# A change to a kernel

A Trainium2 kernel in raw Bass for eight cores. Each change is traced through the code before it is run; then its result is given, and at the end why.

## The inputs

From the reference program:

~~~python
kernel_name = 'mk_macaron_d1_jaxref_r4_f9b17d'
~~~

The reference program's inputs, by name, type and shape, before any split over the cores:

~~~text
L0_attn_x: float32 [4, 512, 512]
L0_attn_Wq: float32 [2048, 512]
L0_attn_Wk: float32 [2048, 512]
L0_attn_Wv: float32 [2048, 512]
L0_attn_Wa: float32 [2048, 512]
L0_attn_ba: float32 [2048]
L0_attn_Wb: float32 [16, 512]
L0_attn_bb: float32 [16]
L0_attn_qconv_w: float32 [2048, 4]
L0_attn_qconv_b: float32 [2048]
L0_attn_kconv_w: float32 [2048, 4]
L0_attn_kconv_b: float32 [2048]
L0_attn_vconv_w: float32 [2048, 4]
L0_attn_vconv_b: float32 [2048]
L0_attn_Wg: float32 [2048, 512]
L0_attn_Wo: float32 [512, 2048]
L0_attn_ln_w: float32 [128]
L0_attn_ln_b: float32 [128]
L0_ffn_lut: float32 [16]
L0_ffn_gate_idx: int32 [1376, 512]
L0_ffn_up_idx: int32 [1376, 512]
L0_ffn_down_idx: int32 [512, 1376]
~~~

## The kernel

This version passes the check below. Parts that the changes do not touch are left out, as marked.

~~~python
from contextlib import ExitStack
import concourse.bass as bass
from concourse import mybir
F32 = mybir.dt.float32
F32R = mybir.dt.float32r
BF16 = mybir.dt.bfloat16
I32 = mybir.dt.int32
U8 = mybir.dt.uint8
U16 = mybir.dt.uint16
ALU = mybir.AluOpType
ACT = mybir.ActivationFunctionType
CORES = 8
P = 128
B, T, HID = 4, 512, 512
H, D, K = 16, 128, 4
N = H
INTER, LUT = 1376, 16
KH = HID // P
OT = (INTER + P - 1) // P
OLAST = INTER - (OT - 1) * P
TT = T // P
EPS = 1e-5
TL = T * B // CORES
TO = TL // P
SUP, BLK = 32, 8
NB = SUP // BLK
NSUP = T // SUP
QSUP = (T - TL) // SUP
def rows(o):
    return P if o < OT - 1 else OLAST
GU_AT = [2 * KH * P * o for o in range(OT)]
GU = sum(2 * KH * rows(o) for o in range(OT))
WD = OT * HID
def mid(ap, axis, n):
    a = ap.unsqueeze(axis)
    shape = list(a.shape)
    shape[axis] = n
    return a.broadcast_to(shape)
def after(eng, sem, n):
    if n > 0:
        eng.wait_ge(sem, n)
class Space:
    def __init__(self, nc, ctx, tag):
        self.nc, self.ctx, self.tag = nc, ctx, tag
    def sb(self, name, shape, dt=F32):
        return self.ctx.enter_context(self.nc.sbuf_tensor(f"{self.tag}_{name}", shape, dt))
    def ps(self, name, n=1, shape=(P, 512), dt=F32):
        t = [self.ctx.enter_context(self.nc.psum_tensor(f"{self.tag}_{name}{j}", list(shape), dt)) for j in range(n)]
        return t if n > 1 else t[0]
    def sem(self, name):
        return self.ctx.enter_context(self.nc.semaphore(f"{self.tag}_{name}"))
    def sems(self, name, n):
        return [self.sem(f"{name}{j}") for j in range(n)]
def identity_step(pool, ident, sem):
    pool.memset(ident[:, :], 0.0).then_inc(sem, 1)
    pool.wait_ge(sem, 1)
    pool.affine_select(out=ident[:, :], in_=ident[:, :], compare_op=ALU.not_equal, fill=1.0, base=0,
                       pattern=[[-1, P]], channel_multiplier=1).then_inc(sem, 1)
def row_stats(dve, x, n, st, mv, ve, stats):
    for t in range(n):
        dve.bn_stats(st[:, t, :], x[:, t, :]).then_inc(stats, 1)
    dve.wait_ge(stats, n)
    for t in range(n):
        dve.bn_aggr(mv[:, t, :], st[:, t, :]).then_inc(stats, 1)
    dve.wait_ge(stats, 2 * n)
    dve.tensor_scalar(ve[:, :], mv[:, :, 1], EPS, None, ALU.add).then_inc(stats, 1)
def row_norm(dve, x, n, mv, rstd, xn, xn_done):
    for t in range(n):
        dve.tensor_scalar(xn[:, t, :], x[:, t, :], mv[:, t, 0:1], rstd[:, t:t + 1], ALU.subtract, ALU.mult)\
           .then_inc(xn_done, 1)
BASE, BYTE = 129.0, 128.0
DROP = ((0.25, BASE - 0.375), (0.5, BASE - 0.25))
SHIFTS = [shift for _, shift in DROP] + [-BASE * BYTE]
ACT_CAND = 3
def quantised_ffn(nc, xt, ident, x, lut, idx_d, gu_d, wd_d, W, w, w_in):
    with ExitStack() as ctx:
        s_ = Space(nc, ctx, "f1")
        PIECE = 2 * KH * P
        WP = (WD + PIECE - 1) // PIECE
        PIECES = OT + WP
# ... lines 81 to 121 left out
        FIRST = LUT // 2 - ACT_CAND
        STEP = FIRST + 3
        def bits_of(p, i):
            if i == 0:
                pair = po23 if p % 2 and p <= OT else bits
            else:
                pair = po01 if p <= OT else pgu
            return pair[:, 0:width(p)].bitcast(I32)
        def mask_of(p, bit):
            i, byte = {3: (0, 1), 2: (0, 0), 1: (1, 0)}[bit]
            return bits_of(p, i).bitcast(U8)[:, byte::4]
        def buffer_free(eng, p):
            if p >= 2:
                eng.wait_ge(stored[p % 2], 16 * (p // 2))
                if p - 2 < OT:
                    eng.wait_ge(up_done, p - 1)
                else:
                    eng.wait_ge(o_done, TT * (p - 1 - OT))
        def width(p):
            return 2 * KH * rows(p) if p < OT else min(PIECE, WD - (p - OT) * PIECE)
        def start(p):
            return GU_AT[p] if p < OT else GU + (p - OT) * PIECE
        def weight(p, mat, k):
            m = rows(p)
            return lev[p % 2][:, 0, (mat * KH + k) * m:(mat * KH + k + 1) * m]
# ... lines 147 to 149 left out
            def load_idx(p):
                after(sp, bit_done, p - 1)
                after(sp, upper_done, 2 * (p - 1))
                sp.dma_start(idx[p % 2][:, 0:width(p)], idx_d[:, start(p):start(p) + width(p)]).then_inc(idx_in[p % 2], 16)
# ... lines 154 to 170 left out
        def _(pool):
            identity_step(pool, ident, consts_done)
            pool.memset(half[:, :], -0.5).then_inc(consts_done, 1)
            for i, v in enumerate(SHIFTS):
                pool.memset(shift[:, i:i + 1], v).then_inc(consts_done, 1)
            pool.wait_ge(consts_done, 3 + len(SHIFTS))
            pool.wait_ge(stats, 2 * TT + 1)
            pool.tensor_tensor(rstd[:, :], ve[:, :], half[:, :], ALU.pow).then_inc(rstd_done, 1)
# ... lines 179 to 207 left out
        def _(act):
            def shifted(out, src, scale, by):
                b = SHIFTS.index(by)
                return act.activation(out, src, ACT.Identity, bias=shift[:, b:b + 1], scale=scale)
            def drop_bits(p):
                u, w = p % 2, width(p)
                act.wait_ge(idx_in[u], 16 * (p // 2 + 1))
                after(act, mask_done, 2 * p)
                for i, (scale, by) in enumerate(DROP):
                    shifted(upper[i][:, 0:w], idx[u][:, 0:w], scale, by).then_inc(upper_done, 1)
            def spread_bits(p, i):
                if p == 0:
                    act.wait_ge(tp_free, KH)
                if i:
                    after(act, look, STEP * p)
                    if p > OT:
                        act.wait_ge(h_done, OT)
                else:
                    after(act, look, STEP * (p - (1 if p > OT else 2)) + FIRST + 2)
                act.wait_ge(upper_done, 2 * p + i + 1)
                shifted(bits_of(p, i), upper[i][:, 0:width(p)], BYTE, -BASE * BYTE).then_inc(mask_done, 1)
            def candidates(p):
                u, w = p % 2, width(p)
                act.wait_ge(bit_done, p + 1)
                buffer_free(act, p)
                for j in range(FIRST, LUT // 2):
                    words = lev[u][:, j, 0:w].bitcast(U16)
                    for h in range(2):
                        act.activation(words[:, h::2], m0[u][:, 0:w], ACT.Identity, bias=half_of[:, j, 0, h:h + 1],
                                       scale=less[:, j, h:h + 1]).then_inc(cand_done, 1)
            def silu(o):
                m = rows(o)
                act.wait_ge(gate_done, o + 1)
                after(act, h_done, o)
                act.activation(sil[0:m, :], pg[0:m, :], ACT.Silu).then_inc(sil_done, 1)
            act.wait_ge(consts_done, 3 + len(SHIFTS))
            act.wait_ge(tab_done, 3)
            for p in range(PIECES):
# ... lines 246 to 251 left out
                if p == 0:
                    for k in range(KH):
                        act.wait_ge(tp_done, k + 1)
                        act.activation(xnT[:, k, :], po[k][:, :], ACT.Copy).then_inc(tp_free, 1)
                if p == 0 or p > OT:
                    spread_bits(p, 0)
                spread_bits(p, 1)
        @block.vector
        def _(dve):
            def bit0(p):
                u, w = p % 2, width(p)
                dve.wait_ge(idx_in[u], 16 * (p // 2 + 1))
                if p >= 2:
                    dve.wait_ge(look, STEP * (p - 2) + FIRST)
                    dve.wait_ge(cand_done, 2 * ACT_CAND * (p - 1))
                dve.tensor_scalar(m0[u][:, 0:w], idx[u][:, 0:w], 31, 31, ALU.logical_shift_left, ALU.arith_shift_right)\
                   .then_inc(bit_done, 1)
            def first_levels(p):
                u, w = p % 2, width(p)
                after(dve, look, STEP * p)
                buffer_free(dve, p)
                dve.wait_ge(bit_done, p + 1)
                for j in range(FIRST):
                    dve.tensor_scalar(lev[u][:, j, 0:w].bitcast(I32), m0[u][:, 0:w], lutx[:, j:j + 1],
                                      lut_sb[:, 2 * j:2 * j + 1].bitcast(I32), ALU.bitwise_and, ALU.bitwise_xor).then_inc(look, 1)
            def select(p):
                u, w = p % 2, width(p)
                n = STEP * p + FIRST
                dve.wait_ge(cand_done, 2 * ACT_CAND * (p + 1))
                for bit in (3, 2, 1):
                    c = 1 << (bit - 1)
                    dve.wait_ge(mask_done, 2 * p + (2 if bit == 1 else 1))
                    dve.wait_ge(look, n)
                    dve.copy_predicated(lev[u][:, 0:c, 0:w], mid(mask_of(p, bit), 1, c), lev[u][:, c:2 * c, 0:w]).then_inc(look, 1)
                    n += 1
            def hidden(o):
                m = rows(o)
                dve.wait_ge(sil_done, o + 1)
                dve.wait_ge(up_done, o + 1)
                dve.tensor_tensor(hT[0:m, o, :], sil[0:m, :], pu[0:m, :], ALU.mult).then_inc(h_done, 1)
# ... lines 292 to 312 left out
            for t in range(TT):
                dve.wait_ge(o_done, TT * (WP - 1) + t + 1)
                dve.scalar_tensor_tensor(xt[:, t, :], po[t][:, :], 0.5, xt[:, t, :], ALU.mult, ALU.add).then_inc(y_done, 1)
MATS = "kvqag"
BACK = K // 2 * 2
def projections(nc, xt, ident, w, w_in, x1, live, k_d, v_d, a_d, q_d, g_d, b_d, gk_d, gq_d, W, cw_d, ba, Wb, bb):
    with ExitStack() as ctx:
        s_ = Space(nc, ctx, "pr")
        HC = 4
        M = len(MATS)
# ... lines 323 to 332 left out
        RY, RP = 4, 6
# ... lines 334 to 338 left out
        FT, QT, BT = T // P, TL // P, P // BLK
# ... lines 340 to 363 left out
        UNITS = [(h, m) for h in range(H) for m in MATS]
        NCONV, NSIG = 3, 2
        def cols(m):
            return {"q": (T - TL - BACK, T), "g": (T - TL, T)}.get(m, (0, T))
        def conv_no(n):
            return UNITS[n][0] * NCONV + MATS.index(UNITS[n][1])
        def sig_no(n):
            return UNITS[n][0] * NSIG + MATS.index(UNITS[n][1]) - NCONV
        def res_of(h, m):
            return res[m][h // HC % 2][:, :, h % HC, :]
        def conv_of(n):
            yt = y[conv_no(n) % RY]
            src = yt[:, BACK:BACK + TL] if UNITS[n][1] == "q" else yt[:, :]
            return src.rearrange("p (c t) -> p c t", t=SUP)
# ... lines 378 to 483 left out
        def _(act):
            def load_w(h):
                after(act, wl_done, M * (h - 1))
                act.dma_start(w[h % 2][:, :, :, :], W[h]).then_inc(w_in[h % 2], 16)
            def split_w(n):
                h, i = UNITS[n][0], n % M
                act.wait_ge(w_in[h % 2], 16 * (h // 2 + 1))
                after(act, proj_done, n - 2 * M + 1)
                act.activation(wh[h % 2][:, i, :, :], w[h % 2][:, i, :, :], ACT.Copy).then_inc(wh_done, 1)
            for n in range(M):
                split_w(n)
            for k in range(KH):
                act.wait_ge(tp_done, k + 1)
                act.activation(xh[:, k, :], tp[k % 2][:, :], ACT.Copy).then_inc(xh_done, 1)
                act.activation(xnT[:, k, :], tp[k % 2][:, :], ACT.Copy).then_inc(tp_free, 1)
            act.wait_ge(b_mm, 1)
            act.wait_ge(par_in, 16 * 5)
            act.activation(be[:, 1, :], tp[0][0:H, :], ACT.Sigmoid, bias=bbc[:, 0:1]).then_inc(b_sig, 1)
            def gate(n):
                act.wait_ge(conv_done, conv_no(n) + 1)
                act.activation(res_of(*UNITS[n]), conv_of(n), ACT.Sigmoid).then_inc(gate_done, 1)
            for n, (h, m) in enumerate(UNITS):
# ... lines 506 to 526 left out
                if m == "a":
                    act.wait_ge(silu_done, conv_no(M * h) + 1)
                    after(act, gram_mm, h - 1)
                    act.activation(kc[h % 2][:, :].rearrange("p (c t) -> p c t", t=SUP), res_of(h, "k"), ACT.Copy).then_inc(kc_done, 1)
                if n == 0:
                    act.wait_ge(nbT_mm, 1)
                    act.activation(nbT[:, :, :].rearrange("p f n -> p (f n)"), tp[1][:, 0:FT * N], ACT.Copy).then_inc(nbT_done, 1)
                if h < H - 1:
                    split_w(n + M)
# ... lines 536 to 549 left out
            def silu(n):
                dve.wait_ge(gate_done, conv_no(n) + 1)
                r = res_of(*UNITS[n])
                dve.tensor_tensor(r, r, conv_of(n), ALU.mult).then_inc(silu_done, 1)
            def cut(h):
                dve.wait_ge(gram_mm, h + 1)
                if h == 0:
                    dve.wait_ge(same_done, 3)
                after(dve, gram_done, h)
                own = same[:, :, :].rearrange("p b t -> p (b t)")
                dve.tensor_tensor(gm[:, 0:FT, :], tp[0][:, :].rearrange("p (f t) -> p f t", t=P), mid(own, 1, FT), ALU.mult).then_inc(gram_cut, 1)
                dve.tensor_tensor(gm[:, FT:, :], tp[1][:, 0:QT * P].rearrange("p (f t) -> p f t", t=P), mid(own, 1, QT), ALU.mult).then_inc(gram_cut, 1)
            def blocks_of(h):
                dve.wait_ge(gram_cut, 2 * h + 2)
                for out, chunks in ((gk[:, 0:FT - QT + 1, h, :], gm[:, 0:FT - QT + 1, :]), (gk[:, FT - 1:, h, :], gm[:, FT:FT + 1, :]),
                                    (gq[:, :, h, :], gm[:, FT - 1::QT, :])):
                    ins = dve.tensor_reduce(out, chunks.rearrange("p f (b t) -> p f t b", t=BLK), mybir.AxisListType.X, ALU.add)
                ins.then_inc(gram_done, 1)
# ... lines 568 to 593 left out
def scan(nc, k_d, v_d, a_d, q_d, b_d, gk_d, gq_d, o, al_d):
    with ExitStack() as ctx:
        s_ = Space(nc, ctx, "sc")
        GR = 2
        HG = N // GR
        HEADS = [slice(g * HG, (g + 1) * HG) for g in range(GR)]
        TILE = P // SUP
        TG = HG // TILE
        CB = HG * BLK
# ... lines 603 to 609 left out
        DE = two("DE", [P, NB, N, BLK])
        suf = two("suf", [P, NB + 1, N])
        HB = BLK // 2
        Gr = s_.sb("Gr", [P, BLK - 1, NB, N, BLK])
        KN = two("KN", [P, 2, NB, N, HB, HB])
        KF = two("KF", [P, NB, N, HB, HB])
# ... lines 616 to 620 left out
        zt = two("zt", [P, 2, HG, SUP])
        W = two("W", [P, NB - 1, HG, BLK])
        WF = two("WF", [P, HG, SUP])
        wS = two("wS", [CB, D])
        wF = two("wF", [P, TG, D])
        X = [s_.sb(f"X{g}", [CB, NB - 1, 2, HG * (SUP - BLK)]) for g in range(GR)]
        kx = s_.sb("kx", [P, NB, N, BLK])
        XF = [s_.sb(f"XF{g}", [P, TG, 2, TILE * SUP]) for g in range(GR)]
        kS = two("kS", [P, GR * TG, D])
        S = two("S", [P, HG, D])
        aT = s_.sb("aT", [N, D])
        Ab = s_.sb("Ab", [P, N, D])
        ident = s_.sb("ident", [P, P])
        busy = s_.sb("busy", [P, 512], BF16)
        mask = s_.sb("mask", [CB, HG])
        mask_t = s_.sb("mask_t", [P, TILE])
        pU = s_.ps("pU")
        pZ = s_.ps("pZ", GR)
        pC = s_.ps("pC", GR)
        pX = s_.ps("pX")
        pT = s_.ps("pT")
        pW = s_.ps("pW")
        sem, sems = s_.sem, s_.sems
        consts, cleared = sem("consts"), sem("cleared")
        CONSTS, CLEARED = 8, 13
        in_done, v_in, gq_in = sems("in_done", 2), sems("v_in", 2), sems("gq_in", 2)
        g_in = sem("g_in")
        kb_done, r_done, dp_step, de_done = (sem(x) for x in ("kb_done", "r_done", "dp_step", "de_done"))
        f_done, n_step = sem("f_done"), sem("n_step")
        x_mm, x_out, kx_done = (sem(x) for x in ("x_mm", "x_out", "kx_done"))
        t_mm, t_out, al_st, al_ld = (sem(x) for x in ("t_mm", "t_out", "al_st", "al_ld"))
        dq_done = sem("dq_done")
        z_mm, w_mm, w_out, c_mm, u_mm = (sems(x, GR) for x in ("z_mm", "w_mm", "w_out", "c_mm", "u_mm"))
        chain, w_done, wf_done, zf, z_add = (sems(x, GR) for x in ("chain", "w_done", "wf_done", "zf", "z_add"))
        r_out = sems("r_out", GR)
        s_dec, s_sum, os_done = (sems(x, GR) for x in ("s_dec", "s_sum", "os_done"))
        om_done, o_step = sem("om_done"), sem("o_step")
        block = ctx.enter_context(nc.Block())
        def is_q(c):
            return c >= QSUP
        def nq(c):
            return max(0, c - QSUP)
        def loads(c):
            return 16 * sum(4 if is_q(i) else 3 for i in range(c % 2, c + 1, 2))
        def blocks(ap):
            return ap.rearrange("p n (j t) -> p j n t", j=NB)
        CH = 9
        CHAIN = NB * CH
        DP = BLK + NB
        XS = GR * (NB - 1)
        XALL = XS + GR
        ROWS, SUMS = TILE, 2
        WFS = 2
        LAST = NSUP - 1
# ... lines 675 to 677 left out
        def x_no(c, p):
            return p if c == 0 else XS + XALL * (c - 1) + p + min(p // 2, GR)
        def xf_no(c, g):
            return x_no(c + 1, 2 * g + 1) + 1
        def pc(g, c, j):
            c, rem = (c, SUP - (j + 1) * BLK) if j < NB - 1 else (c + 1, SUP)
            w = (1 + is_q(c)) * HG * rem
            return pC[g][:, 0:w].rearrange("p (i n t) -> p i n t", i=1 + is_q(c), n=HG)
        def incoming(g, c, j):
            return pc(g, c, j - 1) if j else pc(g, c - 1, NB - 1)
        def solved(g, c, j):
            return incoming(g, c, j)[:, 0, :, 0:BLK]
        def u_bank(g, b):
            return pZ[g] if b else pU
        def zbank(g):
            return pZ[g][:, :].rearrange("p (i n t) -> p i n t", i=2, t=SUP)
        FILL_START, FILL_CROSS = 8, 3
        FILLS, FILLQ = (4, 4, 4, 4, 4, 4, 2, 8), (3, 3, 3, 3, 3, 3, 2, 6)
        UPDATES = {6: [(0, i) for i in range(TILE)], 0: [(1, i) for i in range(TILE)]}
        def updates(c, p):
            of = c if p >= XS else c - 1
            return [(of, i, r_) for i, r_ in UPDATES.get(p, ()) if 0 <= of < LAST - 1]
        def keys(eng, c):
            u = c % 2
            eng.wait_ge(in_done[u], loads(c))
            if c >= 2:
                eng.wait_ge(x_mm, x_no(c - 2, XS - 1) + 1)
                if c >= 3:
                    eng.wait_ge(x_mm, xf_no(c - 3, GR - 1) + 1)
                for g in range(GR):
                    after(eng, z_mm[g], c - 2)
            eng.tensor_tensor(kbq[u][:, 0, :, :], k[u][:, :, :], b[u][:, 1, :, :], ALU.mult).then_inc(kb_done, 1)
        @block.sync
        def _(sp):
# ... lines 712 to 728 left out
            def load_grams(c):
                after(sp, f_done, c)
                after(sp, n_step, 12 * (c - 1) + 6)
                for j in range(NB):
                    src = gk_d[c:c + 1, j, 1:].rearrange("c t n s -> c t (n s)").broadcast_to([P, BLK - 1, N * BLK])
                    sp.dma_start(Gr[:, :, j, :, :].rearrange("p t n s -> p t (n s)"), src).then_inc(g_in, 16)
            def load_values(c):
                u = c % 2
                if c >= 2:
                    for g in range(GR):
                        sp.wait_ge(chain[g], CHAIN * (c - 1))
                    after(sp, om_done, BLK * nq(c - 1))
                sp.dma_start(r[u][:, :, :], v_d[:, c]).then_inc(v_in[u], 16)
            def load_queries(c):
                u = c % 2
                after(sp, o_step, BLK * nq(c - 1))
                sp.dma_start(Gq[u][:, :, :, :, :], gq_d[c - QSUP:c - QSUP + 1].broadcast_to([P, NB, BLK, N, BLK])).then_inc(gq_in[u], 16)
# ... lines 746 to 764 left out
        def _(pool):
# ... lines 766 to 782 left out
            def decays(c):
                u = c % 2
                if c >= 2:
                    for g in range(GR):
                        pool.wait_ge(wf_done[g], WFS * (c - 1))
                        pool.wait_ge(zf[g], NB * (c - 1))
                        if is_q(c - 2):
                            pool.wait_ge(os_done[g], NB * nq(c - 1))
                    pool.wait_ge(t_mm, al_no(c - 2) + 1)
                after(pool, de_done, c)
# ... lines 793 to 809 left out
            def solve_rows(c):
# ... lines 811 to 813 left out
                if c >= 2:
                    for g in range(GR):
                        pool.wait_ge(chain[g], CHAIN * (c - 1))
                n = 12 * c
                dec = Dp[:, :, :, :, :].rearrange("p j n s t -> p (j n) s t")
# ... lines 819 to 831 left out
                pool.wait_ge(n_step, n + 8)
                pool.tensor_tensor(f[:, :, 8:14:5], f[:, :, 8:14:5], pq[:, :, 0:2], ALU.add).then_inc(n_step, 1)
                pool.tensor_tensor(f[:, :, 12:13], f[:, :, 12:13], pq[:, :, 2:3], ALU.add).then_inc(n_step, 1)
                pool.wait_ge(n_step, n + 10)
                pool.tensor_tensor(pq[:, :, 2:3], f[:, :, 13:14], f[:, :, 4:5], ALU.mult).then_inc(n_step, 1)
                pool.wait_ge(n_step, n + 11)
                pool.tensor_tensor(f[:, :, 12:13], f[:, :, 12:13], pq[:, :, 2:3], ALU.add).then_inc(n_step, 1)
            def q_pairs(c):
                u = c % 2
                pool.wait_ge(gq_in[u], 16 * (nq(c) // 2 + 1))
                for s in range(BLK):
                    f = Gq[u][:, :, s, :, s:]
                    pool.tensor_tensor(f, f, Dp[:, :, :, s, s + 1:], ALU.mult).then_inc(dq_done, 1)
            def o_mult(c):
                u = c % 2
                pool.wait_ge(dq_done, BLK * nq(c + 1))
                for lo, hi in ((0, NB),) if c < LAST else ((0, NB - 1), (NB - 1, NB)):
                    for g in range(GR):
                        pool.wait_ge(r_out[g], NB * nq(c) + hi)
                    for s in range(BLK):
                        f = Gq[u][:, lo:hi, s, :, s:]
                        e = blocks(r[u][:, :, :])[:, lo:hi, :, s:s + 1]
                        ins = pool.tensor_tensor(f, f, e.broadcast_to([P, hi - lo, N, BLK - s]), ALU.mult)
                        if hi == NB:
                            ins.then_inc(om_done, 1)
            def state_decay(c, g):
                pool.wait_ge(al_ld, 16 * (c + 1))
                pool.wait_ge(z_mm[g], c + 1)
                after(pool, s_sum[g], SUMS * c)
                pool.tensor_tensor(S[g][:, :, :], S[g][:, :, :], Ab[:, HEADS[g], :], ALU.mult).then_inc(s_dec[g], 1)
# ... lines 862 to 880 left out
        def _(pe):
            def turn(no, srcs):
                after(pe, t_out, no)
                for i, src in enumerate(srcs):
                    rows_ = src.shape[1]
                    last = pe.transpose(pT[0:rows_, i * D:(i + 1) * D], src, ident[:, :])
                last.then_inc(t_mm, 1)
            def tiles(t, first):
                return [t[:, first + TILE * i:first + TILE * (i + 1), :].rearrange("p n t -> p (n t)") for i in range(TG)]
            def k_tiles(c, g):
                pe.wait_ge(in_done[c % 2], loads(c))
                turn(kt_no(c, g), tiles(k[c % 2], g * HG))
            def decay_rows(c):
                pe.wait_ge(dp_step, DP * (c + 1))
                turn(al_no(c), [suf[c % 2][:, 0, :]])
            def cross(c, j, g):
                u, rem = c % 2, SUP - (j + 1) * BLK
                if j == 0 and g == 0:
                    pe.wait_ge(kx_done, c + 1)
                    pe.wait_ge(kb_done, c + 1)
                    pe.wait_ge(in_done[u], loads(c))
                after(pe, x_out, x_no(c, GR * j + g))
                for i in range(1 + is_q(c)):
                    last = pe.matmul(pX[0:CB, i * HG * rem:(i + 1) * HG * rem], kx[:, j, HEADS[g], :].rearrange("p n t -> p (n t)"),
                                     kbq[u][:, i, HEADS[g], (j + 1) * BLK:], start=True, stop=True)
                last.then_inc(x_mm, 1)
            def cross_super(c, g):
                Q = 1 + is_q(c + 1)
                after(pe, x_out, xf_no(c, g))
                for t in range(TG):
                    hs = slice(g * HG + t * TILE, g * HG + (t + 1) * TILE)
                    for i in range(Q):
                        at = (t * Q + i) * P
                        last = pe.matmul(pX[:, at:at + P], k[c % 2][:, hs, :].rearrange("p n t -> p (n t)"),
                                         kbq[(c + 1) % 2][:, i, hs, :], start=True, stop=True)
                last.then_inc(x_mm, 1)
            def z_start(c, g):
                u = c % 2
                pe.wait_ge(kb_done, c + 1)
                pe.wait_ge(in_done[u], loads(c))
                for i in range(GR):
                    after(pe, s_sum[i], SUMS * (c - 1))
                if c >= 2:
                    pe.wait_ge(zf[g], NB * (c - 1))
                for n in range(HG):
                    last = pe.matmul(zbank(g)[:, 0:1 + is_q(c), n, :], S[g][:, n, :],
                                     kbq[u][:, 0:1 + is_q(c), g * HG + n, :], start=True, stop=True)
                last.then_inc(z_mm[g], 1)
            def turn_w(c, g, j):
                n = NB * c + j
                pe.wait_ge(w_done[g], (NB - 1) * c + j + 1)
                pe.wait_ge(zf[g], n + 1)
                if is_q(c):
                    pe.wait_ge(os_done[g], NB * nq(c) + j + 1)
                    pe.wait_ge(r_out[g], NB * nq(c) + j + 1)
                pe.transpose(pC[g][0:CB, 0:D], W[g][:, j, :, :].rearrange("p n t -> p (n t)"), ident[:, :]).then_inc(w_mm[g], 1)
            def correct(c, g, j):
                pe.wait_ge(x_out, x_no(c, GR * j + g) + 1)
                pe.wait_ge(w_out[g], (NB - 1) * c + j + 1)
                w = (1 + is_q(c)) * HG * (SUP - (j + 1) * BLK)
                pe.matmul(pC[g][:, 0:w], wS[g][:, :], X[g][:, j, :, :].rearrange("p i x -> p (i x)")[:, 0:w],
                          start=True, stop=True).then_inc(c_mm[g], 1)
            def correct_super(c, g):
                Q = 1 + is_q(c + 1)
                pe.wait_ge(wf_done[g], WFS * (c + 1))
                turn(wf_no(c, g), tiles(WF[g], 0))
                if is_q(c):
                    pe.wait_ge(os_done[g], NB * nq(c + 1))
                    pe.wait_ge(r_out[g], NB * nq(c + 1))
                pe.wait_ge(x_out, xf_no(c, g) + 1)
                pe.wait_ge(t_out, wf_no(c, g) + 1)
                for t in range(TG):
                    last = pe.matmul(pc(g, c, NB - 1)[:, :, t * TILE:(t + 1) * TILE, :], wF[g][:, t, :], XF[g][:, t, 0:Q, :],
                                     start=True, stop=True)
                last.then_inc(c_mm[g], 1)
            def update(c, g, i):
                if i >= 2:
                    pe.wait_ge(u_mm[g], ROWS * c + i - 1)
                elif i:
                    pe.wait_ge(zf[g], NB * (c + 1))
                elif g:
                    pe.wait_ge(s_sum[0], SUMS * c + 1)
                else:
                    after(pe, s_sum[1], SUMS * c - 1)
                at, half = slice(SUP * i, SUP * (i + 1)), u_bank(g, i % 2)[:, i // 2 * TG * D:]
                for t in range(TG):
                    last = pe.matmul(half[:, t * D:(t + 1) * D], kS[c % 2][at, g * TG + t, :], wF[g][at, t, :], start=True, stop=True)
                last.then_inc(u_mm[g], 1)
            def stay_busy(n):
                for _ in range(n):
                    pe.matmul(pW[:, :], busy[:, 0:P], busy[:, :], start=True, stop=True)
            pe.wait_ge(consts, CONSTS)
            pe.wait_ge(cleared, CLEARED)
            stay_busy(FILL_START)
            for g in range(GR):
                k_tiles(0, g)
            for p in range(XS):
                cross(0, p // GR, p % GR)
                stay_busy(FILL_CROSS)
            for c in range(NSUP):
                more = c < LAST
                for p in range(XALL if more else XS):
                    j, g = p // GR, p % GR
                    if j < NB - 1:
                        turn_w(c, g, j)
                    else:
                        correct_super(c, g)
                    if j < NB - 1 and more:
                        cross(c + 1, j, g)
                    if j < NB - 1:
                        correct(c, g, j)
                    if p == 0 and more:
                        decay_rows(c)
                    for u in updates(c, p):
                        update(*u)
                    if more and p in (3, 5):
                        z_start(c + 1, p // 4)
                    if more and p in (4, 5):
                        k_tiles(c + 1, p - 4)
                    if more and p in (1, 3):
                        cross_super(c, p // 2)
                    stay_busy((FILLQ if is_q(c) else FILLS)[p])
        @block.scalar
        def _(act):
            def ends(c):
                u = c % 2
                act.wait_ge(dp_step, DP * c + BLK)
                for g in range(GR):
                    after(act, wf_done[g], WFS * (c - 1))
                act.activation(DE[u][:, :, :, :], Dp[:, :, :, :, BLK], ACT.Copy).then_inc(de_done, 1)
            def turn(no, dst, n=TG, lanes=P):
                act.wait_ge(t_mm, no + 1)
                act.activation(dst, pT[0:lanes, 0:n * D], ACT.Copy).then_inc(t_out, 1)
            def copy_k(c, g):
                after(act, u_mm[g], ROWS * (c - 1))
                turn(kt_no(c, g), kS[c % 2][:, g * TG:(g + 1) * TG, :].rearrange("p t d -> p (t d)"))
            def copy_decays(c):
                after(act, al_st, 16 * c)
                turn(al_no(c), aT[:, :], 1, N)
            def order_k(c):
                act.wait_ge(in_done[c % 2], loads(c))
                if c:
                    act.wait_ge(x_mm, x_no(c - 1, XS - 1) + 1)
                act.activation(kx[:, :, :, :], blocks(k[c % 2][:, :, :]), ACT.Copy).then_inc(kx_done, 1)
            def masked(dst, src, mask_, ins_of):
                for n in range(mask_.shape[1]):
                    ins = act.activation(dst[..., n, :], src[..., n, :], ACT.Copy, scale=mask_[:, n:n + 1])
                ins.then_inc(ins_of, 1)
            def x_mask(c, j, g):
                Q, rem = 1 + is_q(c), SUP - (j + 1) * BLK
                w = Q * HG * rem
                act.wait_ge(x_mm, x_no(c, GR * j + g) + 1)
                after(act, c_mm[g], NB * (c - 1) + j + 1)
                split = lambda ap: ap.rearrange("p (i n t) -> p i n t", i=Q, n=HG)
                masked(split(X[g][:, j, :, :].rearrange("p i x -> p (i x)")[:, 0:w]), split(pX[0:CB, 0:w]), mask, x_out)
            def xf_mask(c, g):
                Q = 1 + is_q(c + 1)
                act.wait_ge(x_mm, xf_no(c, g) + 1)
                after(act, c_mm[g], NB * c)
                masked(XF[g][:, :, 0:Q, :].rearrange("p t i (n s) -> p t i n s", n=TILE),
                       pX[:, 0:TG * Q * P].rearrange("p (t i n s) -> p t i n s", t=TG, i=Q, n=TILE), mask_t, x_out)
            act.wait_ge(consts, CONSTS)
            act.wait_ge(cleared, CLEARED)
# ... lines 1044 to 1046 left out
            ends(0)
            for p in range(XS):
                x_mask(0, p // GR, p % GR)
            for c in range(NSUP):
                more = c < LAST
                if more:
                    order_k(c + 1)
                for p in range(XALL if more else XS):
                    j, g = p // GR, p % GR
                    if j < NB - 1:
                        act.wait_ge(w_mm[g], (NB - 1) * c + j + 1)
                        after(act, c_mm[g], NB * c + j)
                        act.activation(wS[g][:, :], pC[g][0:CB, 0:D], ACT.Copy).then_inc(w_out[g], 1)
                    else:
                        after(act, u_mm[g], ROWS * c)
                        turn(wf_no(c, g), wF[g][:, :, :].rearrange("p t d -> p (t d)"))
                    if j < NB - 1 and more:
                        x_mask(c + 1, j, g)
                    if p == 0 and more:
                        copy_decays(c)
                    if more and p in (4, 5):
                        copy_k(c + 1, p - 4)
                    if more and p in (1, 3):
                        xf_mask(c, p // 2)
                    if more and p == XS:
                        ends(c + 1)
        @block.vector
        def _(dve):
            def at(c, j):
                return CHAIN * c + CH * j
            def begin(c, g, j):
                u, n, Q = c % 2, at(c, j), is_q(c)
                rb, rp = r[u][:, HEADS[g], j * BLK:(j + 1) * BLK], solved(g, c, j)
                if j == 0 and g == 0:
                    dve.wait_ge(dp_step, DP * (c + 1))
                    dve.wait_ge(r_done, c + 1)
                src, zc = z0[:, :, :], incoming(g, c, j)
                if c or j:
                    m = NB * c + j
                    dve.wait_ge(c_mm[g], m)
                    dve.wait_ge(zf[g], m)
                    dve.tensor_tensor(zc, zt[g][:, 0:1 + Q, :, j * BLK:], zc, ALU.add).then_inc(z_add[g], 1)
                    dve.wait_ge(z_add[g], m)
                    src = rp
                after(dve, chain[g], n)
                dve.tensor_tensor(rp, src, D0[u][:, j, HEADS[g], 0:BLK], ALU.mult).then_inc(chain[g], 1)
                dve.wait_ge(chain[g], n + 1)
                dve.tensor_tensor(rp, rb, rp, ALU.add).then_inc(chain[g], 1)
                if Q:
                    dve.tensor_tensor(o[:, nq(c), HEADS[g], j * BLK:(j + 1) * BLK], zc[:, 1, :, 0:BLK], D0[u][:, j, HEADS[g], 1:],
                                      ALU.mult).then_inc(os_done[g], 1)
            def mult(c, g, j, i):
                u, n = c % 2, at(c, j) + 2 + (0, 2, 5)[i]
                f = KF[u][:, j, HEADS[g]] if i == 1 else KN[u][:, i // 2, j, HEADS[g]]
                x = solved(g, c, j)[:, :, HB * (i // 2):HB * (i // 2) + HB]
                if j == 0 and i == 0:
                    dve.wait_ge(f_done, c + 1)
                    dve.wait_ge(n_step, 12 * (c + 1))
                dve.wait_ge(chain[g], n)
                dve.tensor_tensor(tmp[g][:, :, :, :], f, mid(x, 2, HB), ALU.mult).then_inc(chain[g], 1)
            def total(c, g, j, i):
                n = at(c, j) + 3 + (0, 2, 5)[i]
                x = solved(g, c, j)
                dst = (x[:, :, 0:HB], red[g][:, :, :], x[:, :, HB:])[i]
                dve.wait_ge(chain[g], n)
                dve.tensor_reduce(dst, tmp[g][:, :, :, :], mybir.AxisListType.X, ALU.add).then_inc(chain[g], 1)
            def lower(c, g, j):
                x = solved(g, c, j)[:, :, HB:]
                dve.wait_ge(chain[g], at(c, j) + 6)
                dve.tensor_tensor(x, red[g][:, :, :], x, ALU.add).then_inc(chain[g], 1)
            def finish(c, g, j):
                u = c % 2
                src, dec = solved(g, c, j), DE[u][:, j, HEADS[g], :]
                if j == 0:
                    dve.wait_ge(de_done, c + 1)
                dve.wait_ge(chain[g], at(c, j + 1))
                if is_q(c):
                    dve.tensor_copy(r[u][:, HEADS[g], j * BLK:(j + 1) * BLK], src).then_inc(r_out[g], 1)
                if j == NB - 1 and c == LAST:
                    return
                if j < NB - 1:
                    after(dve, w_mm[g], (NB - 1) * (c - 1) + j + 1)
                    after(dve, wf_done[g], WFS * c)
                    dve.tensor_tensor(W[g][:, j, :, :], dec, src, ALU.mult).then_inc(w_done[g], 1)
                else:
                    dve.tensor_tensor(WF[g][:, :, j * BLK:], dec, src, ALU.mult).then_inc(wf_done[g], 1)
            def carry(c, g, j):
                Q = is_q(c)
                rem = SUP - (j + 1) * BLK
                A = mid(mid(D0[c % 2][:, j, HEADS[g], BLK], 2, rem), 1, 1 + Q)
                zn = zt[g][:, 0:1 + Q, :, (j + 1) * BLK:]
                if c or j:
                    dve.tensor_tensor(zn, A, incoming(g, c, j)[:, :, :, BLK:], ALU.mult).then_inc(zf[g], 1)
                else:
                    dve.memset(zn, 0.0).then_inc(zf[g], 1)
            def carry_super(c, g):
                Q = is_q(c + 1)
                A = mid(mid(suf[c % 2][:, 0, HEADS[g]], 2, SUP), 1, 1 + Q)
                dve.wait_ge(z_mm[g], c + 1)
                dve.wait_ge(z_add[g], NB * c + NB - 1)
                dve.tensor_tensor(zt[g][:, 0:1 + Q, :, :], zbank(g)[:, 0:1 + Q], A, ALU.mult).then_inc(zf[g], 1)
            def to_end(c, g):
                dve.wait_ge(w_done[g], (NB - 1) * (c + 1))
                after(dve, t_mm, wf_no(c - 1, g) + 1 if c else 0)
                dst = WF[g][:, :, 0:SUP - BLK].rearrange("p n (j s) -> p j n s", s=BLK)
                dve.tensor_tensor(dst, W[g][:, :, :, :], mid(suf[c % 2][:, 1:NB, HEADS[g]], 3, BLK), ALU.mult).then_inc(wf_done[g], 1)
            def o_add(c, s):
                u = c % 2
                ov = blocks(o[:, nq(c), :, :])[:, :, :, s:]
                if s == 0:
                    for g in range(GR):
                        dve.wait_ge(os_done[g], NB * nq(c + 1))
                dve.wait_ge(om_done, BLK * nq(c) + s + 1)
                after(dve, o_step, BLK * nq(c) + s)
                dve.tensor_tensor(ov, ov, Gq[u][:, :, s, :, s:], ALU.add).then_inc(o_step, 1)
            def add_update(c, g, b):
                dve.wait_ge(s_dec[g], c + 1)
                dve.wait_ge(u_mm[g], ROWS * c + b + 3)
                part = S[g][:, :, :].rearrange("p (t k b) d -> p k t b d", k=2, b=2)[:, :, :, b]
                new = u_bank(g, b)[:, :].rearrange("p (k t d) -> p k t d", k=2, d=D)
                dve.tensor_tensor(part, new, part, ALU.add).then_inc(s_sum[g], 1)
            dve.memset(busy[:, :], 1.0).then_inc(cleared, 1)
            dve.memset(z0[:, :, :], 0.0).then_inc(cleared, 1)
# ... lines 1170 to 1182 left out
                def put(cond, key, fn, *args):
                    if cond:
                        w.setdefault(key, []).append((fn, args))
# ... lines 1186 to 1201 left out
                def between(*key):
                    for fn, args in work.get(key, ()):
                        fn(*args)
# ... lines 1205 to 1236 left out
def out_ffn(nc, o, g_d, x1, out, Wo, lnw_d, lnb_d, gu_d, wd_d):
    with ExitStack() as ctx:
        s_ = Space(nc, ctx, "ou")
        C = TL // SUP
# ... lines 1241 to 1245 left out
        R = 2
        sq = [s_.sb(f"sq{j}", [P, N, SUP]) for j in range(R)]
        COLS = N * SUP // P
# ... lines 1249 to 1262 left out
        ident = s_.sb("ident", [P, P])
# ... lines 1264 to 1280 left out
        def flat(ap):
            return ap.rearrange("p n t -> p (n t)")
        @block.sync
        def _(sp):
            sp.dma_start(lnw[:, :], lnw_d.rearrange("(c o) -> c o", o=1)).then_inc(ln_in, 16)
            sp.dma_start(lnb[:, :], lnb_d.rearrange("(c o) -> c o", o=1)).then_inc(ln_in, 16)
            sp.dma_start(g[:, :, :, :], g_d).then_inc(g_in, 16)
            sp.dma_start(wo[:, :, :], Wo).then_inc(w_in, 16)
            sp.dma_start(x[:, :, :], x1.rearrange("(t p) h -> p t h", p=P)).then_inc(x_in, 16)
            sp.dma_start(gu[:, :], gu_d).then_inc(gu_in, 16)
            sp.dma_start(wd[:, :, :].rearrange("p a h -> p (a h)"), wd_d).then_inc(wd_in, 16)
            for t in range(TO):
                sp.wait_ge(y_done, t + 1)
                sp.dma_start(out[t * P:(t + 1) * P, :], x[:, t, :]).then_inc(y_out, 16)
            sp.wait_ge(y_out, 16 * TO)
# ... lines 1296 to 1310 left out
        def _(pe):
            def stay_busy(n, bank):
                for _ in range(n):
                    pe.matmul(bank[:, :], busy[:, 0:P], busy[:, :], start=True, stop=True)
            def mean(c):
                after(pe, c_done, c - 1)
                pe.matmul(pm[c % 2][:, :], avg[:, :], flat(o[:, c, :, :]), start=True, stop=True).then_inc(m_done, 1)
            def var(c):
                pe.wait_ge(sq_done, c + 1)
                for i in range(COLS):
                    at = c * COLS + i
                    last = pe.matmul(pr[:, at:at + 1], flat(sq[c % R][:, :, :])[:, i * P:(i + 1) * P], avg[:, 0:1],
                                     start=True, stop=True)
                last.then_inc(v_done, 1)
            def spread(c):
                pe.wait_ge(r_done, 1 + c // (C // 2))
                after(pe, n_done, c - 1)
                for i in range(COLS):
                    at = c * COLS + i
                    last = pe.matmul(pv[c % 2][:, i * P:(i + 1) * P], rs[:, at:at + 1].broadcast_to([P, P]), ident[:, :],
                                     start=True, stop=True)
                last.then_inc(rb_done, 1)
# ... lines 1333 to 1375 left out
        def _(act):
            def square(c):
                act.wait_ge(c_done, c + 1)
                after(act, v_done, c - R + 1)
                act.activation(sq[c % R][:, :, :], o[:, c, :, :], ACT.Square).then_inc(sq_done, 1)
            def affine(c):
                act.wait_ge(n_done, c + 1)
                act.activation(o[:, c, :, :], o[:, c, :, :], ACT.Identity, bias=lnb[:, 0:1], scale=lnw[:, 0:1]).then_inc(a_done, 1)
# ... lines 1384 to 1388 left out
            for k in range(KH):
                act.wait_ge(tp_done, k + 1)
                act.activation(xnT[:, k, :], (pt, pr)[k % 2][:, 0:TL], ACT.Copy).then_inc(tp_free, 1)
            for a in range(OT):
                m = rows(a)
# ... lines 1394 to 1397 left out
        def _(dve):
            def centre(c):
                dve.wait_ge(m_done, c + 1)
                oc = flat(o[:, c, :, :])
                dve.tensor_tensor(oc, oc, pm[c % 2][:, :], ALU.subtract).then_inc(c_done, 1)
            def scale(c):
                dve.wait_ge(rb_done, c + 1)
                oc = flat(o[:, c, :, :])
                dve.tensor_tensor(oc, oc, pv[c % 2][:, :], ALU.mult).then_inc(n_done, 1)
            def gate(c):
                dve.wait_ge(a_done, c + 1)
                dve.tensor_tensor(og[:, :, c * SUP:(c + 1) * SUP], o[:, c, :, :], g[:, c, :, :], ALU.mult).then_inc(og_done, 1)
            for c in range(C):
                centre(c)
                if c % (C // 2) == C // 2 - 1:
                    dve.wait_ge(v_done, c + 1)
                    h = slice((c + 1 - C // 2) * COLS, (c + 1) * COLS)
                    dve.tensor_scalar(ve[:, h], pr[:, h], EPS * D, None, ALU.add).then_inc(e_done, 1)
            dve.wait_ge(g_in, 16)
            for c in range(C + 1):
# ... lines 1418 to 1422 left out
            for t in range(TO):
                dve.wait_ge(p_done, t + 1)
                dve.tensor_tensor(x[:, t, :], x[:, t, :], po[t][:, :], ALU.add).then_inc(x2_done, 1)
                dve.wait_ge(x2_done, t + 1)
                dve.bn_stats(st[:, t, :], x[:, t, :]).then_inc(stats, 1)
                dve.wait_ge(stats, 3 * t + 1)
                dve.bn_aggr(mv[:, t, :], st[:, t, :]).then_inc(stats, 1)
                dve.wait_ge(stats, 3 * t + 2)
                dve.tensor_scalar(va[:, t:t + 1], mv[:, t, 1:2], EPS, None, ALU.add).then_inc(stats, 1)
                dve.wait_ge(rstd_done, t + 1)
                dve.tensor_scalar(xn[:, t, :], x[:, t, :], mv[:, t, 0:1], rstd[:, t:t + 1], ALU.subtract, ALU.mult)\
# ... lines 1434 to 1439 left out
            for t in range(TO):
                dve.wait_ge(o_done, t + 1)
                dve.scalar_tensor_tensor(x[:, t, :], po[t][:, :], 0.5, x[:, t, :], ALU.mult, ALU.add).then_inc(y_done, 1)
def program(nc, t):
    def scratch(name, shape):
        return nc.dram_tensor(name, tuple(shape), F32, kind="Internal").ap()
# ... lines 1446 to 1452 left out
        xt, ident = s_.sb("xt", [P, TT, HID]), s_.sb("ident", [P, P])
# ... lines 1454 to 1457 left out
    with nc.sbuf_tensor("o", [P, NSUP - QSUP, N, SUP], F32) as o:
        scan(nc, k_d, v_d, a_d, q_d, b_d, gk_d, gq_d, o, al_d)
        out_ffn(nc, o, g_d, x1, t["out"], t["Wo"], t["ln_w"], t["ln_b"], gu_d, wd_d)
def kernel(**inputs):
# ... lines 1462 to 1486 left out
    t = {k[3:]: nc.dram_tensor(k, v.shape, mybir.dt.from_np(v.dtype), kind="ExternalInput").ap() for k, v in maps[0].items()}
    t["out"] = nc.dram_tensor("out", (TL, HID), F32, kind="ExternalOutput").ap()
# ... lines 1489 to 1492 left out
~~~

## The check

Each version is built for the chip and then run in the instruction-level simulator with its race detector on. The run must end, and the outputs must be finite and agree with the reference within bounds. A version can fail by a data race, a semaphore race, a deadlock, NaN or inf, wrong values, a read of memory that it has not written, or a refusal by the build. The simulator fills memory that was never written with NaN and refuses most reads of bytes that still belong to an earlier tile. The race detector takes semaphore waits and drains, with what follows from them, as order. Queue order serves between TensorE's matmuls and transposes, except in the row-tile case below; on another engine it does not order a compute instruction's write after an earlier compute instruction's read, whatever the distance. It also counts as data races, when nothing orders them, two engines on one PSUM bank and 32-partition quadrant, reads included; two matmuls from different row tiles of one tiling mode into one bank and quadrant; and two Pool instructions in which different Q7 cores both read or both write the same 16 partitions, the cores being counted from each operand's start partition. A wait on an engine's compute instruction covers its earlier compute instructions. Most reads of SBUF or PSUM bytes last written under another tensor's name are refused, padding included.

## Change 1, to the kernel above

~~~diff
--- before.py
+++ after.py
@@ -651,7 +651,7 @@
         t_mm, t_out, al_st, al_ld = (sem(x) for x in ("t_mm", "t_out", "al_st", "al_ld"))
         dq_done = sem("dq_done")
         z_mm, w_mm, w_out, c_mm, u_mm = (sems(x, GR) for x in ("z_mm", "w_mm", "w_out", "c_mm", "u_mm"))
-        chain, w_done, wf_done, zf, z_add = (sems(x, GR) for x in ("chain", "w_done", "wf_done", "zf", "z_add"))
+        chain, w_done, wf_done, zf = (sems(x, GR) for x in ("chain", "w_done", "wf_done", "zf"))
         r_out = sems("r_out", GR)
         s_dec, s_sum, os_done = (sems(x, GR) for x in ("s_dec", "s_sum", "os_done"))
         om_done, o_step = sem("om_done"), sem("o_step")
@@ -687,12 +687,14 @@
             return pc(g, c, j - 1) if j else pc(g, c - 1, NB - 1)
         def solved(g, c, j):
             return incoming(g, c, j)[:, 0, :, 0:BLK]
+        def w_bank(g):
+            return pT[0:CB, (TG + g) * D:(TG + g + 1) * D]
         def u_bank(g, b):
             return pZ[g] if b else pU
         def zbank(g):
             return pZ[g][:, :].rearrange("p (i n t) -> p i n t", i=2, t=SUP)
         FILL_START, FILL_CROSS = 8, 3
-        FILLS, FILLQ = (4, 4, 4, 4, 4, 4, 2, 8), (3, 3, 3, 3, 3, 3, 2, 6)
+        FILLS, FILLQ = (3, 3, 3, 3, 3, 3, 1, 7), (2, 2, 2, 2, 2, 2, 1, 5)
         UPDATES = {6: [(0, i) for i in range(TILE)], 0: [(1, i) for i in range(TILE)]}
         def updates(c, p):
             of = c if p >= XS else c - 1
@@ -926,32 +928,33 @@
                     last = pe.matmul(zbank(g)[:, 0:1 + is_q(c), n, :], S[g][:, n, :],
                                      kbq[u][:, 0:1 + is_q(c), g * HG + n, :], start=True, stop=True)
                 last.then_inc(z_mm[g], 1)
-            def turn_w(c, g, j):
-                n = NB * c + j
-                pe.wait_ge(w_done[g], (NB - 1) * c + j + 1)
-                pe.wait_ge(zf[g], n + 1)
+            def keep_z(c, g, j):
+                pe.wait_ge(zf[g], NB * c + j + 1)
                 if is_q(c):
                     pe.wait_ge(os_done[g], NB * nq(c) + j + 1)
                     pe.wait_ge(r_out[g], NB * nq(c) + j + 1)
-                pe.transpose(pC[g][0:CB, 0:D], W[g][:, j, :, :].rearrange("p n t -> p (n t)"), ident[:, :]).then_inc(w_mm[g], 1)
+                new = pc(g, c, j)
+                pe.matmul(new, ident[:, :], zt[g][:, 0:new.shape[1], :, SUP - new.shape[3]:], start=True, stop=False)
+            def turn_w(c, g, j):
+                pe.wait_ge(w_done[g], (NB - 1) * c + j + 1)
+                after(pe, w_out[g], (NB - 1) * c + j)
+                pe.transpose(w_bank(g), W[g][:, j, :, :].rearrange("p n t -> p (n t)"), ident[:, :]).then_inc(w_mm[g], 1)
             def correct(c, g, j):
                 pe.wait_ge(x_out, x_no(c, GR * j + g) + 1)
                 pe.wait_ge(w_out[g], (NB - 1) * c + j + 1)
                 w = (1 + is_q(c)) * HG * (SUP - (j + 1) * BLK)
                 pe.matmul(pC[g][:, 0:w], wS[g][:, :], X[g][:, j, :, :].rearrange("p i x -> p (i x)")[:, 0:w],
-                          start=True, stop=True).then_inc(c_mm[g], 1)
+                          start=False, stop=True).then_inc(c_mm[g], 1)
             def correct_super(c, g):
                 Q = 1 + is_q(c + 1)
                 pe.wait_ge(wf_done[g], WFS * (c + 1))
                 turn(wf_no(c, g), tiles(WF[g], 0))
-                if is_q(c):
-                    pe.wait_ge(os_done[g], NB * nq(c + 1))
-                    pe.wait_ge(r_out[g], NB * nq(c + 1))
+                keep_z(c, g, NB - 1)
                 pe.wait_ge(x_out, xf_no(c, g) + 1)
                 pe.wait_ge(t_out, wf_no(c, g) + 1)
                 for t in range(TG):
                     last = pe.matmul(pc(g, c, NB - 1)[:, :, t * TILE:(t + 1) * TILE, :], wF[g][:, t, :], XF[g][:, t, 0:Q, :],
-                                     start=True, stop=True)
+                                     start=False, stop=True)
                 last.then_inc(c_mm[g], 1)
             def update(c, g, i):
                 if i >= 2:
@@ -983,6 +986,7 @@
                     j, g = p // GR, p % GR
                     if j < NB - 1:
                         turn_w(c, g, j)
+                        keep_z(c, g, j)
                     else:
                         correct_super(c, g)
                     if j < NB - 1 and more:
@@ -1056,7 +1060,7 @@
                     if j < NB - 1:
                         act.wait_ge(w_mm[g], (NB - 1) * c + j + 1)
                         after(act, c_mm[g], NB * c + j)
-                        act.activation(wS[g][:, :], pC[g][0:CB, 0:D], ACT.Copy).then_inc(w_out[g], 1)
+                        act.activation(wS[g][:, :], w_bank(g), ACT.Copy).then_inc(w_out[g], 1)
                     else:
                         after(act, u_mm[g], ROWS * c)
                         turn(wf_no(c, g), wF[g][:, :, :].rearrange("p t d -> p (t d)"))
@@ -1082,11 +1086,7 @@
                     dve.wait_ge(r_done, c + 1)
                 src, zc = z0[:, :, :], incoming(g, c, j)
                 if c or j:
-                    m = NB * c + j
-                    dve.wait_ge(c_mm[g], m)
-                    dve.wait_ge(zf[g], m)
-                    dve.tensor_tensor(zc, zt[g][:, 0:1 + Q, :, j * BLK:], zc, ALU.add).then_inc(z_add[g], 1)
-                    dve.wait_ge(z_add[g], m)
+                    dve.wait_ge(c_mm[g], NB * c + j)
                     src = rp
                 after(dve, chain[g], n)
                 dve.tensor_tensor(rp, src, D0[u][:, j, HEADS[g], 0:BLK], ALU.mult).then_inc(chain[g], 1)
@@ -1143,7 +1143,7 @@
                 Q = is_q(c + 1)
                 A = mid(mid(suf[c % 2][:, 0, HEADS[g]], 2, SUP), 1, 1 + Q)
                 dve.wait_ge(z_mm[g], c + 1)
-                dve.wait_ge(z_add[g], NB * c + NB - 1)
+                dve.wait_ge(c_mm[g], NB * c + NB - 1)
                 dve.tensor_tensor(zt[g][:, 0:1 + Q, :, :], zbank(g)[:, 0:1 + Q], A, ALU.mult).then_inc(zf[g], 1)
             def to_end(c, g):
                 dve.wait_ge(w_done[g], (NB - 1) * (c + 1))
~~~

### Trace

1. The diff, hunk by hunk.
   - Semaphores: the pair `z_add` is dropped.
   - `w_bank(g)` is new: `pT[0:CB, (TG+g)*D:(TG+g+1)*D]`. `FILLS` and `FILLQ` shrink.
   - PE: `keep_z` is new and writes the `pC[g]` region through `ident` with `start=True, stop=False`. `turn_w` transposes into `w_bank(g)` and waits `w_done` and `w_out`. `correct` and `correct_super` use `start=False`, and `correct_super` calls `keep_z`.
   - PE loop: `keep_z` follows `turn_w`.
   - ACT: the copy into `wS[g]` reads `w_bank(g)`.
   - DVE: `begin` loses its add and its `zf` and `z_add` waits. `carry_super` waits `c_mm[g] >= NB*c+3`.

2. Shapes. HG = 16/2 = 8, TILE = 4, TG = 2, CB = 64. `w_bank(0)` is columns 256:384 and `w_bank(1)` is 384:512, on partitions 0:64. `pT` is 512 fp32 columns, one bank of 2 KiB. `turn` uses columns 0:256 of that bank, so bytes are disjoint but the bank is shared. An fp32 transpose of [128, 64] gives [64, 128], which fits. No memory is added.

3. Does the accumulation add onto the right columns? For j=0, `pc` is `(1+q)*8*24` columns, 192 or 384. `keep_z` writes exactly `0:w`, reading `zt[..., 8:]`, which `carry` wrote. For the super step it is 256 or 512 columns, within the limit. `start=True` clears the bank's bits and sets them on those columns, and the following `start=False` adds. The two t slices in `correct_super` lie inside the region `keep_z` set. Between `keep_z` and `correct` only `cross` runs, in `pX`. The sum equals the removed DVE addition.

4. Does `keep_z` overwrite data in `pC[g]` still being read? It waits `zf >= 4c+j+1`, which covers `carry`'s read of the old region. `turn_w` before it on PE waited `w_done >= 3c+j+1`, covering `finish`. For query chunks it waits `os_done` and `r_out`. At the super step, `wf_done >= 2(c+1)` covers the last `finish`. On ACT, `wS` no longer reads `pC`. This side closes.

5. Is `zt` rewritten while PE reads it? `carry(c,g,j+1)` follows `begin(c,g,j+1)`, which reads `incoming` after `c_mm >= 4c+j+1`. That increment comes from `correct(c,g,j)`, after `keep_z(c,g,j)` on PE. `carry_super` waits 4c+3, set by `correct(c,g,2)`. For the last piece, `begin(c+1,g,0)` waits 4c+4, before `carry(c+1,g,0)` overwrites. Closed.

6. Does the new wait set form a cycle? First trip, c=0, g=0, j=0: `turn_w` needs `w_done[0] >= 1` and no `w_out`. `keep_z` needs `zf[0] >= 1` from `carry`'s memset. `correct` needs `w_out[0] >= 1`, which ACT gives after `w_mm[0] >= 1`. Middle, c=1, j=1: `after(w_out[g], 4)` was already met when `correct(1,g,0)` waited for 3+0+1 = 4. Super step: `keep_z` needs `zf >= 4(c+1)` from `carry_super`, needing `c_mm >= 4c+3` and `z_mm >= c+1`, neither of which comes from `correct_super(c)`. No cycle appears in the printed lines.

7. Who else touches the bank of `pT`? PE writes it in `k_tiles`, `decay_rows`, the WF turn and now `turn_w`. ACT reads it in `copy_k`, `copy_decays`, the `wF` copy and now the `wS` copy. A `turn` waits `after(pe, t_out, no)`, so it follows all earlier turn copies. A `turn` after a `turn_w` is also safe against the `wS` copy, because `correct` in the same p waited for `w_out[g]`. The remaining direction is a `turn_w` after a `turn`.

8. First trip, c=0. At p=0 PE runs `turn_w(0,0,0)`, `keep_z`, `cross(1,0,0)`, `correct(0,0,0)`, then `decay_rows(0)`, whose `t_mm` increment lets ACT run `copy_decays(0)`: `act.activation(dst, pT[0:lanes, 0:n * D], ...)` on partitions 0:16. `updates(0,0)` is empty, as of = -1. PE then issues three filler matmuls and, at p=1, `turn_w(0,1,0)`. Its waits are `w_done[1] >= 1` and `after(pe, w_out[1], 0)`, which is empty. It writes partitions 0:64 of the `pT` bank. Does either wait imply the ACT copy ended?

9. `w_done[1] >= 1` comes from DVE `finish(0,1,0)`, which needs `de_done >= 1` (ACT `ends(0)`, before the c loop), `chain[1]`, and earlier DVE work resting on `f_done`, `n_step`, `dp_step` and `r_done`. None carries `t_out` of the decay copy. DVE waits on `s_dec`, the end of the route `t_out`, `al_st`, `al_ld`, `s_dec`, only in `add_update`, whose `u_mm` needs updates PE issues at p=6 or later. So PE's write and ACT's read in bank `pT`, quadrant 0, are unordered.

10. Middle trip, p=4 to 5 with c < LAST. `k_tiles(c+1,0)` at p=4 writes `pT[0:128, 0:256]`, and ACT's `copy_k(c+1,0)` reads all 128 partitions. PE continues to p=5 and `turn_w(c,1,2)`, waiting `w_done[1] >= 3c+3` and `w_out[1] >= 3c+2`. The first depends on `begin(c,1,2)`, which needs `c_mm[1] >= 4c+2`, given at p=3, before `k_tiles`. The second was given at p=3 too. Neither covers `t_out` for this tile turn. The partitions 0:64 overlap the copy in two quadrants. The previous kernel put this transpose in `pC[g]`, where that read did not exist.

11. Could disjoint columns excuse it? The Trainium skill's page PSUM — Partial Sum Buffer says that different addresses in one bank and quadrant still collide between TensorE writes and ScalarE reads. The check counts this as a data race. At c=LAST there is no `k_tiles` or `decay_rows`, so the last trip does not add cases.

12. DVE schedule lines are left out, among them `spare`. An additional DVE wait there is not guessed at, and no printed line makes DVE wait on `t_out`. The `zt` reuse and the semaphore counts hold. The ranked fault is the `pT` bank shared by `turn_w` and ACT's unfinished turn copy, first possible at c=0, p=1 and again at p=5. The forecast is a data race through a PSUM bank conflict.

Verdict before the run: it fails with a data race (chance of passing: 5 in 100).

### Result

The version failed with a data race.

~~~text
PsumBankConflict: PSUM bank conflict (core 0): Activation READ(sc_pT0) and the earlier PE WRITE(sc_pT0) both use PSUM bank 6, partitions 0-31, and nothing orders them: the earlier instruction is PE instruction #1241 and engine Activation is only synchronized with PE instructions through #1237.
Prior Instruction I-5742 :  PE Matmult wait:S[sc_w_done1]>=1 out=[dt.float32@sc_pT0_set+384:[[512, 64], [1, 128]]] in=[dt.float32@sc_ident_set:[[128, 128], [1, 128]], dt.float32@sc_W1_set:[[192, 128], [1, 64]]] start_tensor_calc=True stop_tensor_calc=True is_transpose=True tile_size=(128, 64) tile_position=(0, 0)  update:S[sc_w_mm1]++1
Current Instruction I-8620 : ACT Activation wait:S[sc_t_mm]>=3 out=[dt.float32@sc_aT_set:[[128, 16], [1, 128]]] in=[dt.float32@sc_pT0_set:[[512, 16], [1, 128]], 0, 1, 0] func=ActivationFunctionType.Copy  update:S[sc_t_out]++1
~~~

## Why change 1 failed

Another version passed the same check. Against the failing version:

~~~diff
--- before.py
+++ after.py
@@ -687,8 +687,6 @@
             return pc(g, c, j - 1) if j else pc(g, c - 1, NB - 1)
         def solved(g, c, j):
             return incoming(g, c, j)[:, 0, :, 0:BLK]
-        def w_bank(g):
-            return pT[0:CB, (TG + g) * D:(TG + g + 1) * D]
         def u_bank(g, b):
             return pZ[g] if b else pU
         def zbank(g):
@@ -938,7 +936,7 @@
             def turn_w(c, g, j):
                 pe.wait_ge(w_done[g], (NB - 1) * c + j + 1)
                 after(pe, w_out[g], (NB - 1) * c + j)
-                pe.transpose(w_bank(g), W[g][:, j, :, :].rearrange("p n t -> p (n t)"), ident[:, :]).then_inc(w_mm[g], 1)
+                pe.transpose(pW[0:CB, 0:D], W[g][:, j, :, :].rearrange("p n t -> p (n t)"), ident[:, :]).then_inc(w_mm[g], 1)
             def correct(c, g, j):
                 pe.wait_ge(x_out, x_no(c, GR * j + g) + 1)
                 pe.wait_ge(w_out[g], (NB - 1) * c + j + 1)
@@ -954,7 +952,7 @@
                 pe.wait_ge(t_out, wf_no(c, g) + 1)
                 for t in range(TG):
                     last = pe.matmul(pc(g, c, NB - 1)[:, :, t * TILE:(t + 1) * TILE, :], wF[g][:, t, :], XF[g][:, t, 0:Q, :],
-                                     start=False, stop=True)
+                                     start=False, stop=(t == TG - 1))
                 last.then_inc(c_mm[g], 1)
             def update(c, g, i):
                 if i >= 2:
@@ -1060,7 +1058,7 @@
                     if j < NB - 1:
                         act.wait_ge(w_mm[g], (NB - 1) * c + j + 1)
                         after(act, c_mm[g], NB * c + j)
-                        act.activation(wS[g][:, :], w_bank(g), ACT.Copy).then_inc(w_out[g], 1)
+                        act.activation(wS[g][:, :], pW[0:CB, 0:D], ACT.Copy).then_inc(w_out[g], 1)
                     else:
                         after(act, u_mm[g], ROWS * c)
                         turn(wf_no(c, g), wF[g][:, :, :].rearrange("p t d -> p (t d)"))
~~~

The message names the pair. `turn_w(0,1,0)` is the PE transpose that waits `S[sc_w_done1]>=1` and writes `sc_pT0_set+384`, from `w_bank(1)`. The other access is `copy_decays(0)`, the ACT read that waits `S[sc_t_mm]>=3`.

PE issues `decay_rows(0)`, three filler matmuls (`FILLS[0]` is 3), then that transpose. This matches ACT being synchronized "through #1237" while the write is #1241. The transpose waits only `w_done[1]`, since `after(pe, w_out[1], 0)` is empty. DVE's `w_done` carries no `t_out` from the printed lines. Columns 0:128 and 384:512 differ, but both are in bank 6, partitions 0-31. The rule comes from the message and the stated check, and the Trainium skill's PSUM page agrees.

Formerly the transpose went to `pC[g]`, where no `t_out` copy reads.

The repair drops `w_bank` and uses `pW[0:CB, 0:D]` in `turn_w` and in the ACT copy. Besides these, only PE's `stay_busy` touches `pW` in the printed lines, and `correct` waits for `w_out[g]` before the fillers and the next transpose. That cures the conflict. The `stop` edit plays no part in curing this conflict.

The failing version could also go wrong on the chip if the two accesses overlap in time: the PSUM page gives `PSUM_COLLISION` and wrong reads (not run).

The trace in hindsight. Steps 8 and 9 decided it: "PE then issues three filler matmuls" and neither wait carries the end of `copy_decays(0)`, which is the pair in the message. Step 11 settled that disjoint columns do not help. Step 9 rested partly on left-out DVE schedule lines, as step 12 says; the result settles that no hidden wait orders this pair. Step 10's second case, `copy_k(c+1,0)` against `turn_w(c,1,2)`, was not reported (not run); the passing version does not have it, because `turn_w` no longer writes `pT`. The pass supports steps 3 to 6 on the accumulation (with the `stop` edit), `zt` reuse and absence of a deadlock in the simulator only.

To carry over. When a PE write moves into spare columns of a PSUM bank, list every other engine's read of that bank and quadrant and find a wait for each in both directions; a wait that covers the write's own previous reader need not cover the bank's other readers, such as one issued after it.
